# A change to a kernel

A Trainium2 kernel in raw Bass. Each change is traced through the code before it is run; then its result is given, and at the end why.

## The inputs

From the reference program:

~~~python
kernel_name = 'mk_prb_d4_jaxref_r8_1f27cb'
~~~

The reference program's inputs, by name, type and shape:

~~~text
L0_attn_hidden_states: float32 [8, 256, 128]
L0_attn_Wq: float32 [128, 128]
L0_attn_Wk: float32 [128, 128]
L0_attn_Wv: float32 [128, 128]
L0_attn_Wlr: float32 [32, 128]
L0_attn_Wg: float32 [128, 128]
L0_attn_Wo: float32 [128, 128]
L0_attn_cq: float32 [128, 4]
L0_attn_ck: float32 [128, 4]
L0_attn_cv: float32 [128, 4]
L0_attn_W_in_init: float32 [1, 4, 16, 8]
L0_attn_W_out_init: float32 [1, 4, 16, 8]
L0_attn_ln_g: float32 [8]
L0_attn_ln_b: float32 [8]
L0_ffn_ternary_weight: int32 [128, 128]
L0_ffn_bias: float32 [128]
L0_ffn_act_scale: float32 []
L1_attn_W_DQ: float32 [64, 8]
L1_attn_W_UQ: float32 [8, 64]
L1_attn_W_DKV: float32 [128, 8]
L1_attn_W_UKV: float32 [16, 128]
L1_attn_W_QR: float32 [64, 8]
L1_attn_W_KR: float32 [64, 8]
L1_attn_W_O: float32 [8, 8]
L1_attn_q_norm_w: float32 [8]
L1_attn_k_norm_w: float32 [8]
L1_ffn_gate_w: float32 [8, 128]
L1_ffn_expert_w1: float32 [8, 128, 256]
L1_ffn_expert_w2: float32 [8, 256, 128]
L1_ffn_ln_gamma: float32 [128]
L1_ffn_ln_beta: float32 [128]
L2_attn_wq: float32 [128, 128]
L2_attn_wk: float32 [128, 128]
L2_attn_wv: float32 [128, 128]
L2_attn_wo: float32 [128, 128]
L2_attn_bo: float32 [128]
L2_ffn_Wg: float32 [16, 128]
L2_ffn_bg: float32 [16]
L2_ffn_Wgu: float32 [16, 128, 256]
L2_ffn_bgu: float32 [16, 256]
L2_ffn_Wd: float32 [16, 128, 128]
L2_ffn_bd: float32 [16, 128]
L3_attn_g1: float32 [128]
L3_attn_b1: float32 [128]
L3_attn_Wa: float32 [128, 128]
L3_attn_ba: float32 [128]
L3_attn_Wb: float32 [128, 128]
L3_attn_bb: float32 [128]
L3_attn_Wc: float32 [128, 128]
L3_attn_bc: float32 [128]
L3_attn_g2: float32 [128]
L3_attn_b2: float32 [128]
L3_attn_W1: float32 [128, 512]
L3_attn_bm1: float32 [512]
L3_attn_W2: float32 [512, 128]
L3_attn_bm2: float32 [128]
L3_ffn_w_gate: float32 [352, 128]
L3_ffn_w_up: float32 [352, 128]
L3_ffn_w_down: float32 [128, 352]
~~~

## The kernel

This version passes the check below. Parts that the changes do not touch are left out, as marked.

~~~python
import math
from contextlib import ExitStack
import concourse.bass as bass
from concourse import mybir
ALU = mybir.AluOpType
ACT = mybir.ActivationFunctionType
AX = mybir.AxisListType
F32 = mybir.dt.float32
BF16 = mybir.dt.bfloat16
F32R = mybir.dt.float32r
I32 = mybir.dt.int32
B, L, D = 8, 256, 128
H = 16
HD = D // H
P = 128
NT = B * L // P
TPB = L // P
N = B * L
CH = 512
# ... lines 20 to 22 left out
def rep(ap, axis, n):
    shape = list(ap.shape)
    return ap.unsqueeze(axis).to_broadcast(shape[:axis] + [n] + shape[axis:])
# ... lines 26 to 33 left out
        self.engine, self.semaphore, self.base, self.turn, self.count = engine, semaphore, 0, 0, 0
# ... lines 35 to 39 left out
    def then(self, instruction):
        self.mark(instruction)
        self.settle()
    def enter(self, i, per_turn):
        self.base, self.count, self.turn, self.per_turn = self.base + self.count, 0, i * per_turn, per_turn
    def leave(self, turns):
        assert self.count == self.per_turn, (self.count, self.per_turn)
        self.base, self.count, self.turn = self.base + turns * self.per_turn, 0, 0
# ... lines 48 to 54 left out
        self.eye16 = self.keep("eye16", [P, P], BF16)
# ... lines 56 to 58 left out
    def sem(self, name):
        self.sems.append(self.nc.alloc_semaphore(name=name))
        return self.sems[-1]
# ... lines 62 to 105 left out
def layer_norm(core, name, src, dst, dstT, eps, gain=None, shift=None, ready=None, loads=(), zero=()):
    nc = core.nc
    with ExitStack() as local:
        def sb(n, shape, dtype=F32):
            return local.enter_context(nc.sbuf_tensor(f"{name}_{n}", shape, dtype))
# ... lines 111 to 170 left out
CK = 16
NCK = L // CK
DI = 4
# ... lines 174 to 177 left out
HH = H // 2
# ... lines 179 to 182 left out
        def sb(n, shape, dtype=F32):
            return local.enter_context(core.nc.sbuf_tensor(f"l0_{n}", shape, dtype))
        self.core, self.weights_dram = core, weights_dram
# ... lines 186 to 188 left out
        self.weights = sb("weights", [D, SLOTS, 48])
        self.taps, self.tap_last = sb("taps", [P, 3, TAPS]), sb("tap_last", [P, 3])
        self.first = sb("first", [P, 2, DI])
        self.ln_g, self.ln_b = sb("ln_g", [P, HD]), sb("ln_b", [P, HD])
        self.rows = [sb(f"rows{j}", [P, NCK, B, 2, CK]) for j in range(3)]
# ... lines 194 to 224 left out
        order.then(pool.affine_select(out=self.norm_back[:, :, :], in_=self.norm_back[:, :, :], compare_op=ALU.not_equal, fill=1.0,
                                      base=0, pattern=[[-H, B], [-1, H], [0, HD]], channel_multiplier=1))
# ... lines 227 to 231 left out
        for at in range(4):
# ... lines 233 to 235 left out
        order.then(pool.affine_select(out=self.token_sel[:, :, :, :], in_=self.token_sel[:, :, :, :], compare_op=ALU.not_equal,
                                      fill=1.0, base=0, pattern=[[-64, 2], [-1, HH], [-HH, 8]], channel_multiplier=1))
# ... lines 238 to 243 left out
        order.then(pool.affine_select(out=self.later[:, :], in_=self.later[:, :], compare_op=ALU.is_gt, fill=0.0,
                                      base=0, pattern=[[-1, P]], channel_multiplier=1))
        for sign, base in ((1, 0), (-1, CK - 1)):
# ... lines 247 to 249 left out
        for j, weights in enumerate((self.w_in, self.w_out)):
# ... lines 251 to 263 left out
def l0_project(core, fast):
    nc = core.nc
    BANKS = 4
    SETS = 8
    with ExitStack() as local:
        def sb(n, shape):
            return local.enter_context(nc.sbuf_tensor(f"l0p_{n}", shape, F32))
# ... lines 271 to 281 left out
        v_ready, silued, squared, summed = (core.sem(f"l0p_{n}") for n in ("v_ready", "silued", "squared", "summed"))
# ... lines 283 to 476 left out
def l0_scan(core, fast):
# ... lines 478 to 480 left out
    SET = 2 * STATE
    RATE_IN, RATE_OUT = 0, 1
    with ExitStack() as local:
        def sb(n, shape):
            return local.enter_context(nc.sbuf_tensor(f"l0s_{n}", shape, F32))
# ... lines 486 to 489 left out
        SETS = ("own", "out", "in")
# ... lines 491 to 510 left out
        def sem(n):
            return core.sem(f"l0s_{n}")
        drawn = sem("drawn")
        scored, down, exped, ready = ({n: sem(f"{n}_{x}") for n in SETS} for x in ("scored", "down", "exped", "ready"))
# ... lines 515 to 528 left out
        with nc.Block() as block:
            @block.tensor
            def _(pe):
# ... lines 532 to 543 left out
                def add(first, count, toks, c, shares):
                    for g in range(2):
                        for b4 in range(4):
                            rows = slice(32 * b4, 32 * b4 + 32)
                            sums = w_ps[:, b4, first * SET:(first + count) * SET].rearrange("p (w g s) -> p w g s", w=count, g=2)
# ... lines 549 to 616 left out
            def _(act):
                def exponent(n, c, part=slice(0, 2 * SET), scale=1.0):
                    act.wait_ge(down[n], c + 1)
                    nc.scalar.activation(exp_ps[n][:, part], shifted[n][:, part], ACT.Exp, scale=scale).then_inc(exped[n], 1)
# ... lines 621 to 670 left out
            def _(dve):
                order = Order(dve, dve_order)
                def lower(n, c, size, part=slice(0, 2)):
                    dve.wait_ge(scored[n], c + 1)
                    cols = slice(part.start * SET, part.stop * SET)
                    tops = top[n][:, cols.start // size:cols.stop // size]
# ... lines 677 to 690 left out
                def mask(weights, which):
                    sums = w_ps[:, :, which * SET:(which + 1) * SET].rearrange("p b (g s) -> p b g s", g=2)
                    return nc.vector.tensor_tensor(weights[:, :, :, :].rearrange("p g b s -> p b g s"), sums,
                                                   rep(rep(fast.w_mask[:, :, :].rearrange("p h i -> p (h i)"), 1, 2), 1, 4), ALU.mult)
# ... lines 695 to 728 left out
def l0_finish(core, fast, w_gate_dram, w_out_dram, ternary_dram, bias_dram, act_scale_dram):
# ... lines 730 to 734 left out
    BANKS, PER_BANK = 4, NCK // 4
    with ExitStack() as local:
        def sb(n, shape, dtype=F32):
            return local.enter_context(nc.sbuf_tensor(f"l0f_{n}", shape, dtype))
# ... lines 739 to 751 left out
        heads = ps("heads", [D, BANKS, PER_BANK, 2, 4, CK])
# ... lines 753 to 762 left out
        with nc.Block() as block:
# ... lines 764 to 813 left out
            def _(dve):
# ... lines 815 to 847 left out
                for bank in range(BANKS):
                    dve.wait_ge(spread, bank + 1)
# ... lines 850 to 860 left out
MASKED = -1e30
E1, F1 = 8, 256
G1 = E1 + 2 * D
class Route:
    PARTS = 4
    def __init__(self, core, local, stage, experts, choices, columns, drams):
        def sb(n, shape, dtype=F32):
            return local.enter_context(core.nc.sbuf_tensor(f"{stage}r_{n}", shape, dtype))
        self.core, self.experts, self.choices = core, experts, choices
        self.tiles = NT * choices + experts - 1
        self.rows_dram, self.done_dram = drams
        self.sent = [sb(f"sent{i}", [P, NT, columns]) for i in range(choices)]
        self.xn = self.sent[0][:, :, 0:D]
        self.rows = sb("rows", [P, self.tiles, columns])
        self.ranks, self.carry = sb("ranks", [P, experts]), sb("carry", [P, experts, NT])
        self.before, self.all = sb("before", [P, P]), sb("all", [P, P])
# ... lines 877 to 883 left out
        self.at, self.slot = sb("at", [P, choices, NT]), [sb(f"slot{i}", [P, NT], I32) for i in range(choices)]
# ... lines 885 to 893 left out
    def zero(self):
# ... lines 895 to 897 left out
        pool.iota(self.rows[:, :, D:D + 1].bitcast(I32), [[P, self.tiles], [1, 1]], base=N * self.choices,
                  channel_multiplier=1).then_inc(self.blank, 1)
# ... lines 900 to 911 left out
        pool.affine_select(out=self.before[:, :], in_=self.before[:, :], compare_op=ALU.is_gt, fill=0.0, base=0,
                           pattern=[[1, P]], channel_multiplier=-1).then_inc(self.drawn, 1)
# ... lines 914 to 935 left out
    def count(self, pe, earlier, totals):
        nc = self.core.nc
        pe.wait_ge(self.picked, 1)
        hits = self.any_hit[:, :, :].rearrange("p t e -> p (t e)")
        nc.tensor.matmul(earlier, self.before[:, :], hits, start=True, stop=True)
        nc.tensor.matmul(totals, self.all[:, :], hits, start=True, stop=True).then_inc(self.counted, 1)
# ... lines 942 to 957 left out
    def place(self, order, earlier):
# ... lines 959 to 961 left out
        for i in range(self.choices):
            order.then(nc.vector.tensor_tensor(self.over[:, 0:NT, :], self.spare[:, :, :], self.hit[i][:, :, :], ALU.mult))
            order.then(nc.vector.tensor_reduce(self.at[:, i, :], self.over[:, 0:NT, :], AX.X, ALU.add))
            nc.vector.tensor_copy(self.slot[i][:, :], self.at[:, i, :]).then_inc(self.placed, 1)
# ... lines 966 to 971 left out
    def spread_rows(self, i, tiles):
        pool = self.core.nc.gpsimd
        pool.wait_ge(self.placed, i + 1)
        pool.wait_ge(self.blanked, 16)
        for t in tiles:
            pool.indirect_dma_start(self.rows_dram, bass.IndirectOffsetOnAxis(ap=self.slot[i][:, t:t + 1], axis=0),
                                    self.sent[i][:, t, :], None).then_inc(self.spread, 16)
    def fetch_rows(self, sp):
        sp.wait_ge(self.spread, 16 * NT * self.choices)
        rows = self.rows_dram.rearrange("(t p) d -> p t d", p=P)
# ... lines 982 to 997 left out
class Latent:
    def __init__(self, core, local):
        def sb(n, shape, dtype=F32):
            return local.enter_context(core.nc.sbuf_tensor(f"l1_{n}", shape, dtype))
# ... lines 1002 to 1009 left out
        self.causal = sb("causal", [P, 4, P], BF16)
    def stage_values(self, core, b, i, staged):
        for t in range(TPB):
            v = self.va[:, bass.ds(b * TPB + t, 1), 0:D].rearrange("p o (h d) -> p (o h) d", d=HD)
            core.nc.gpsimd.tensor_copy(self.v_of[i][:, t, :, 0:HD], v).then_inc(staged, 1)
    def rows_of(self, b):
        return self.qkT[:, :, bass.ds(b * L, L)]
def l1_project(core, lat, loads, wo, router):
    nc = core.nc
    with ExitStack() as local:
        def sb(n, shape, dtype=F32):
            return local.enter_context(nc.sbuf_tensor(f"l1p_{n}", shape, dtype))
# ... lines 1022 to 1034 left out
        first = [ps(f"first{i}", [P, G1]) for i in range(2)]
        second = [ps(f"second{i}", [P, 2 * D]) for i in range(2)]
# ... lines 1037 to 1042 left out
        squared, summed, rooted = core.sem("l1p_squared"), core.sem("l1p_summed"), core.sem("l1p_rooted")
# ... lines 1044 to 1050 left out
        with nc.Block() as block:
# ... lines 1052 to 1058 left out
            def _(pool):
# ... lines 1060 to 1063 left out
                order.then(nc.gpsimd.affine_select(out=quad_of[:, :, :], in_=quad_of[:, :, :], compare_op=ALU.is_ge, fill=0.0,
                                                   base=0, pattern=[[128, 4], [-32, H]], channel_multiplier=1))
                order.mark(nc.gpsimd.affine_select(out=quad_of[:, :, :], in_=quad_of[:, :, :], compare_op=ALU.is_ge, fill=0.0,
                                                   base=31, pattern=[[-128, 4], [32, H]], channel_multiplier=-1))
                sums = lat.w_ctx[:, :, D:D + H]
                order.settle()
                nc.gpsimd.affine_select(out=sums, in_=sums, compare_op=ALU.not_equal, fill=1.0,
                                        base=-HD, pattern=[[128, 4], [-32, H]], channel_multiplier=1).then_inc(masks, 1)
                order.then(nc.gpsimd.memset(set_out[:, :, :, :, :, :, :].rearrange("p a b g j c d -> p (a b g j c d)"), 0.0))
                for which, copies in enumerate((((0, 1), (2, 3)), ((0, 2), (1, 3)))):
                    for half in range(2):
                        for copy in copies[half]:
                            part = set_out[:, which, half, :, :, copy, :]
                            last = nc.gpsimd.affine_select(out=part, in_=part, compare_op=ALU.not_equal, fill=1.0, base=0,
                                                           pattern=[[-4 * HD, 4], [-HD, 4], [-1, HD]], channel_multiplier=1)
                            order.mark(last) if (which, copy) != (1, 3) else last.then_inc(maps_drawn, 1)
                order.then(nc.gpsimd.memset(lat.causal[:, :, :], 0.0))
                order.mark(nc.gpsimd.affine_select(out=lat.causal[:, :, :], in_=lat.causal[:, :, :], compare_op=ALU.is_ge,
                                                   fill=MASKED, base=0, pattern=[[0, 4], [-1, P]], channel_multiplier=1))
# ... lines 1083 to 1087 left out
                for c in range(NC):
# ... lines 1089 to 1092 left out
                    nc.gpsimd.tensor_tensor(k, k, lat.va[:, rows, D:2 * D], ALU.add).then_inc(k_ready, 1)
                    if c == 0:
                        lat.stage_values(core, 0, 0, first_staged)
                    if c == 1:
                        pool.wait_ge(first_high, 1)
                        rest(nc.gpsimd, lat.low[0][:, :, :], lat.rows_of(0), lat.high[0][:, :, :]).then_inc(first_staged, 1)
            @block.tensor
            def _(pe):
# ... lines 1101 to 1107 left out
                def turn(at):
                    which, chunk = TURNS[at]
                    pe.wait_ge((q_ready, k_ready)[which], chunk + 1)
                    if at >= 2:
                        pe.wait_ge(turned_taken, at - 1)
# ... lines 1113 to 1116 left out
                for t in range(NT):
# ... lines 1118 to 1120 left out
                    nc.tensor.matmul(first[t % 2][:, :], tile, wide[:, 0:G1], start=True, stop=True).then_inc(first_made, 1)
                    if t >= 2:
                        pe.wait_ge(second_taken, t - 1)
                    nc.tensor.matmul(second[t % 2][:, :], tile, wide[:, G1:G1 + 2 * D], start=True, stop=True).then_inc(second_made, 1)
# ... lines 1125 to 1127 left out
            def _(act):
                def take(at):
                    which, chunk = TURNS[at]
                    act.wait_ge(turned_made, at + 1)
                    nc.scalar.copy(lat.qkT[:, which, chunk * CH:(chunk + 1) * CH], turned[at % 2][:, :]).then_inc(turned_taken, 1)
                    if TURNS[at] == (1, 0):
                        act.wait_ge(turned_taken, at + 1)
                        nc.scalar.activation(lat.high[0][:, :, :], lat.rows_of(0), ACT.Identity).then_inc(first_high, 1)
                def root(c):
                    rows = slice(c * TPC, (c + 1) * TPC)
                    act.wait_ge(summed, c + 1)
                    nc.scalar.activation(rms[:, rows, :], rms[:, rows, :], ACT.Sqrt, bias=eps_col[:, :], scale=1.0 / HD).then_inc(rooted, 1)
                for t in range(NT):
                    act.wait_ge(first_made, t + 1)
                    nc.scalar.copy(lat.qk[:, t, :], first[t % 2][:, :]).then_inc(first_taken, 1)
                    if t % TPC == TPC - 1:
                        rows = slice(t - TPC + 1, t + 1)
                        act.wait_ge(first_taken, t + 1)
                        nc.scalar.activation(square[:, rows, :], lat.qk[:, rows, 0:2 * D], ACT.Square).then_inc(squared, 1)
# ... lines 1147 to 1157 left out
            def _(dve):
# ... lines 1159 to 1164 left out
                for m, at in enumerate(starts):
                    block_diagonal = wide[:, at:at + D].rearrange("p (h d) -> p h d", d=HD)
# ... lines 1167 to 1169 left out
                for g in range(4):
                    order.mark(nc.vector.tensor_tensor(lat.w_ctx[:, g, 0:D].rearrange("p (h o) -> p h o", o=HD),
# ... lines 1172 to 1175 left out
                def scale(c):
# ... lines 1177 to 1179 left out
                    for j in range(c * TPC, (c + 1) * TPC):
                        qk = lat.qk[:, j, 0:2 * D].rearrange("p (h d) -> p h d", d=HD)
# ... lines 1182 to 1184 left out
                    q = lat.qk[:, rows, 0:D]
                    nc.vector.tensor_tensor(q, q, rep(gain[:, 0:D], 1, TPC), ALU.mult).then_inc(q_ready, 1)
                for t in range(NT):
                    dve.wait_ge(second_made, t + 1)
                    nc.vector.tensor_copy(lat.va[:, t, :], second[t % 2][:, :]).then_inc(second_taken, 1)
                    if t % TPC == TPC - 1:
# ... lines 1191 to 1193 left out
                        nc.vector.tensor_reduce(rms[:, rows, :], square[:, rows, :].rearrange("p t (h d) -> p t h d", d=HD),
                                                AX.X, ALU.add).then_inc(summed, 1)
# ... lines 1196 to 1202 left out
def l1_attention(core, lat, route, experts):
    nc = core.nc
    GROUPS = 4 * B
    AHEAD = 5
    RING = 3
    WIDE = 3 * P
    with ExitStack() as local:
        def sb(n, shape, dtype=F32):
            return local.enter_context(nc.sbuf_tensor(f"l1a_{n}", shape, dtype))
        def ps(n, shape):
            return local.enter_context(nc.psum_tensor(f"l1a_{n}", shape, F32))
        v_of, causal = lat.v_of, lat.causal
        q_rows, k_rows = ([sb(f"{n}{i}", [P, 4, L], F32R) for i in range(RING)] for n in ("q_rows", "k_rows"))
        weights = [sb(f"weights{i}", [P, 2, WIDE]) for i in range(4)]
        tops = [sb(f"tops{i}", [P, H, 3]) for i in range(2)]
# ... lines 1218 to 1223 stand in the diff
        ctx_ps, side = ps("ctx_ps", [P, CH]), ps("side", [P, CH])
        earlier, totals = ctx_ps[:, L:L + NT * E1], ctx_ps[:, L + NT * E1:L + 2 * NT * E1]
        out_ps = side[:, 0:TPB * (D + H)].rearrange("p (t d) -> p t d", t=TPB)
        halved, low_ready, v_staged = core.sem("l1a_halved"), core.sem("l1a_low_ready"), core.sem("l1a_v_staged")
        rows_made, rows_taken = core.sem("l1a_rows_made"), core.sem("l1a_rows_taken")
        picks_drawn, picks_ready, wide_zeroed = core.sem("l1a_picks_drawn"), core.sem("l1a_picks_ready"), core.sem("l1a_wide_zeroed")
# ... lines 1230 to 1241 stand in the diff
                experts.load_affine(sp)
                sp.wait_ge(route.tiled, 1)
                for j in range(Experts.HELD):
                    experts.load(sp, route, j)
                route.fetch_rows(sp)
            @block.gpsimd
            def _(pool):
                order = Order(pool, pool_order)
                def take_rest(b):
                    pool.wait_ge(halved, b)
                    rest(nc.gpsimd, lat.low[b % 2][:, :, :], lat.rows_of(b), lat.high[b % 2][:, :, :]).then_inc(low_ready, 1)
                nc.gpsimd.memset(top_wide[:, :, :, :].bitcast(F32), 0.0).then_inc(wide_zeroed, 1)
                order.then(nc.gpsimd.memset(pick_rows[:, :], 0.0))
                take_rest(1)
                for j in range(4):
                    for at in (0, 4):
                        order.then(nc.gpsimd.affine_select(out=pick_rows[:, :], in_=pick_rows[:, :], compare_op=ALU.not_equal, fill=1.0,
# ... lines 1259 to 1271 stand in the diff
                    which = r // 2
                    if b and r == 0:
                        pe.wait_ge(low_ready, b)
                    for n in range(2):
                        g = r % 2 * 2 + n
                        nc.tensor.matmul(bank[:, n * L:(n + 1) * L], lat.set_out[:, which, 0, g, :], lat.high[b % 2][:, which, :],
                                         start=True, stop=False)
                        last = nc.tensor.matmul(bank[:, n * L:(n + 1) * L], lat.set_out[:, which, 1, g, :], lat.low[b % 2][:, which, :],
                                                start=False, stop=True)
                    last.then_inc(rows_made, 1)
# ... lines 1282 to 1300 stand in the diff
                    if k:
                        pe.wait_ge(exped, 2 * k + s - 1)
                    if g == 0 and s == 0:
                        pe.wait_ge(tops_kept, b + 1)
                    def second(a):
                        rows = row_tile(2 * s + a)
                        nc.tensor.matmul(by_key[:, 2 * s + a, 0:P], kk[rows, g, P:L], q[rows, g, P:L], start=True, stop=False, skip_group_check=True)
                    def first(a):
                        rows = row_tile(2 * s + a)
# ... lines 1310 to 1338 stand in the diff
                            key_second(a)
# ... lines 1340 to 1352 stand in the diff
                        pe.wait_ge(ctx_taken, k)
                    if b and g == 0:
                        pe.wait_ge(v_staged, 2 * b)
                    for t in range(TPB):
                        for j in range(4):
                            w = weights[(2 * k + j // 2) % 4][:, j % 2, :]
                            last = nc.tensor.matmul(ctx_ps[row_tile(j), t * P:L], v_of[b % 2][:, t, 4 * g + j, :],
                                                    w[:, P:WIDE] if t == 0 else w[:, 0:P], start=t == 0, stop=t == TPB - 1, skip_group_check=True)
                    last.then_inc(summed, 1)
                def turn_tops(b):
                    pe.wait_ge(tops_low, b + 1)
                    for n, tile in enumerate((1, 0, 1)):
                        last = nc.tensor.transpose(side[:, n * P:(n + 1) * P], top_wide[:, tile, :, :].rearrange("p j c -> p (j c)").bitcast(F32),
                                                   core.eye[:, :])
                    last.then_inc(tops_turned, 1)
                def project(b):
# ... lines 1369 to 1371 left out
                    for tile in range(TPB):
                        for g in range(4):
                            last = nc.tensor.matmul(out_ps[:, tile, :], ctx_sb[b % 2][:, g, tile * P:(tile + 1) * P],
                                                    lat.w_ctx[:, g, :], start=g == 0, stop=g == 3)
# ... lines 1376 to 1393 stand in the diff
                for k in range(GROUPS):
# ... lines 1395 to 1402 stand in the diff
                                pe.wait_ge(rows_taken, k + 9)
                            else:
                                pe.wait_ge(rows_taken, GROUPS)
                            if b:
                                pe.wait_ge(out_taken, b)
                            turn_tops(b + 1)
                    elif later < B:
                        if g == 0:
                            pe.wait_ge(tops_kept, b + 1)
                        pe.wait_ge(rows_taken, k + 9)
                        if g == 2 and b:
# ... lines 1414 to 1419 stand in the diff
                        project(b - 1)
                    if g == 3 and later < B:
                        pe.wait_ge(tops_kept, b + 2)
                        set_rows_out(later, r, side)
                sums(GROUPS - 1)
                project(B - 1)
            @block.scalar
            def _(act):
                def take_rows(b, r, bank):
                    act.wait_ge(rows_made, 4 * b + r + 1)
                    groups = slice(r % 2 * 2, r % 2 * 2 + 2)
                    out = (q_rows, k_rows)[r // 2][b % RING][:, groups, :].rearrange("p g l -> p (g l)")
                    nc.scalar.activation(out, bank[:, :], ACT.Identity).then_inc(rows_taken, 1)
                def halve(b):
                    if b >= 2:
                        act.wait_ge(rows_made, 4 * (b - 1))
                    nc.scalar.activation(lat.high[b % 2][:, :, :], lat.rows_of(b), ACT.Identity).then_inc(halved, 1)
                def exponent(k, s):
                    at = 2 * k + s
                    act.wait_ge(key_made, at + 1)
                    if at >= 4:
                        act.wait_ge(summed, (at - 4) // 2 + 1)
                    nc.scalar.activation(weights[at % 4][:, :, :], by_key[:, 2 * s:2 * s + 2, 0:WIDE], ACT.Exp).then_inc(exped, 1)
                def round_tops(b):
# ... lines 1444 to 1446 left out
                    for tile in range(TPB):
                        last = nc.scalar.activation(top_wide[:, tile, :, 0:4], tops[b % 2][:, :, 2 - tile].rearrange("p (g j) -> p j g", j=4),
                                                    ACT.Identity, scale=-1.0)
                    last.then_inc(tops_high, 1)
                def take_ctx(k):
                    b, g = divmod(k, 4)
                    act.wait_ge(summed, k + 1)
                    nc.scalar.copy(ctx_sb[b % 2][:, g, :], ctx_ps[:, 0:L]).then_inc(ctx_taken, 1)
                halve(1)
                for r in range(4):
                    take_rows(0, r, by_key[:, r, :])
                halve(2)
# ... lines 1459 to 1465 stand in the diff
                    b, g = divmod(k, 4)
                    later, r = rounds_of(k)
                    exponent(k, 0)
                    if g == 3:
                        if b + 1 < B:
                            round_tops(b + 1)
                    elif later < B:
# ... lines 1473 to 1481 stand in the diff
            @block.vector
            def _(dve):
                order = Order(dve, dve_order)
                def find_tops(k, s):
# ... lines 1486 to 1492 stand in the diff
                    dve.wait_ge(topped, 8 * (b + 1))
                    nc.vector.tensor_tensor(top[:, :, 1], top[:, :, 0], top[:, :, 1], ALU.max).then_inc(tops_ready, 1)
                    dve.wait_ge(tops_high, b + 1)
# ... lines 1496 to 1499 left out
                def keep_tops(b):
                    dve.wait_ge(tops_turned, b + 1)
                    nc.vector.tensor_copy(topT[b % 2][:, :], side[:, 0:WIDE]).then_inc(tops_kept, 1)
                def finish(b):
# ... lines 1504 to 1508 left out
                                                       rep(rsum[:, tile, :], 2, HD), ALU.mult)
                        order.mark(last) if tile == 0 else last.then_inc(out_taken, 1)
                    dve.wait_ge(out_taken, b + 1)
# ... lines 1512 to 1517 stand in the diff
                    find_tops(k, 1)
                join_tops(0)
                find_tops(4, 0)
                find_tops(4, 1)
                keep_tops(0)
                for k in range(GROUPS):
                    b, g = divmod(k, 4)
                    if g == 3 and b + 1 < B:
                        join_tops(b + 1)
# ... lines 1527 to 1532 stand in the diff
                        route.start_tiles(order, totals)
                        route.place(order, earlier)
                    if k == 1:
# ... lines 1536 to 1541 stand in the diff
    def __init__(self, core, local, tiles, w1_dram, w2_dram, gamma_dram, beta_dram):
        def sb(n, shape):
            return local.enter_context(core.nc.sbuf_tensor(f"l1e_{n}", shape, F32))
        self.drams = w1_dram, w2_dram, gamma_dram, beta_dram
# ... lines 1546 to 1553 left out
    def load(self, sp, route, j):
        w1_dram, w2_dram = self.drams[:2]
        at, arrived = j % self.HELD, self.w_in if j < self.HELD else self.later_in[j - self.HELD]
        e = bass.ds(sp.value_load(route.expert[0:1, j:j + 1], min_val=0, max_val=E1 - 1), 1)
        sp.dma_start(self.w1[:, at, :], w1_dram[e].rearrange("o d f -> d (o f)")).then_inc(arrived, 16)
        sp.dma_start(self.w2[:, at, :, :], w2_dram[e].rearrange("o (k p) d -> p (o k) d", p=P)).then_inc(arrived, 16)
    def wait(self, pe, j):
        if j == 0:
            pe.wait_ge(self.w_in, 32 * self.HELD)
        elif j >= self.HELD:
            pe.wait_ge(self.later_in[j - self.HELD], 32)
def l1_experts(core, lat, route, experts):
    nc = core.nc
    HALVES = F1 // P
    T, HELD = route.tiles, Experts.HELD
    with ExitStack() as local:
        def sb(n, shape, dtype=F32):
            return local.enter_context(nc.sbuf_tensor(f"l1e_{n}", shape, dtype))
# ... lines 1572 to 1584 left out
        shifted, exped = core.sem("l1e_shifted"), core.sem("l1e_exped")
# ... lines 1586 to 1593 left out
        with nc.Block() as block:
# ... lines 1595 to 1647 left out
            def _(act):
                act.wait_ge(shifted, 1)
                nc.scalar.activation(expd[:, :, :], expd[:, :, :], ACT.Exp).then_inc(exped, 1)
# ... lines 1651 to 1664 left out
            def _(dve):
# ... lines 1666 to 1668 left out
                def take_rows(j):
                    dve.wait_ge(turned_made, j + 1)
                    if j >= 3:
                        dve.wait_ge(upped, j - 2)
                    nc.vector.tensor_copy(rowsT[j % 3][:, :], turned[j % 2][:, 0:P]).then_inc(turned_taken, 1)
                take_rows(0)
                take_rows(1)
                dve.wait_ge(exped, 1)
# ... lines 1677 to 1707 left out
                for part in near:
                    count = part.stop - part.start
# ... lines 1710 to 1721 left out
        def sb(n, shape, dtype=F32):
            return local.enter_context(core.nc.sbuf_tensor(f"l2_{n}", shape, dtype))
# ... lines 1724 to 1727 left out
class Gated:
    HELD = 20
    def __init__(self, core, local, tiles, wgu_dram, wd_dram):
        def sb(n, shape, dtype=F32):
            return local.enter_context(core.nc.sbuf_tensor(f"l2e_{n}", shape, dtype))
# ... lines 1733 to 1739 left out
    def load(self, sp, route, j):
        wgu_dram, wd_dram = self.drams
        at, arrived = j % self.HELD, self.w_in if j < self.HELD else self.later_in[j - self.HELD]
        e = bass.ds(sp.value_load(route.expert[0:1, j:j + 1], min_val=0, max_val=E2 - 1), 1)
        sp.dma_start(self.wgu[:, at, :], wgu_dram[e].rearrange("o d f -> d (o f)")).then_inc(arrived, 16)
        sp.dma_start(self.wd[:, at, :], wd_dram[e].rearrange("o f d -> f (o d)")).then_inc(arrived, 16)
# ... lines 1746 to 1754 left out
def l2_attention(core, lin, loads, route, gated):
# ... lines 1756 to 1758 left out
    EARLY = 9
    with ExitStack() as local:
        def sb(n, shape, dtype=F32):
            return local.enter_context(nc.sbuf_tensor(f"l2a_{n}", shape, dtype))
# ... lines 1763 to 1772 left out
        q_made, q_cut, q_exped, q_done = (core.sem(f"l2a_q_{n}") for n in ("made", "cut", "exped", "done"))
        t_made, t_cut, t_exped, t_done = (core.sem(f"l2a_t_{n}") for n in ("made", "cut", "exped", "done"))
        v_taken, summed = core.sem("l2a_v_taken"), core.sem("l2a_summed")
        with ExitStack() as first_half, nc.Block() as block:
            work = [first_half.enter_context(nc.psum_tensor(f"l2a_work{i}", [P, TPB, CH], F32)) for i in range(2)]
            s_ps = first_half.enter_context(nc.psum_tensor("l2a_s", [D, B // 2, 2, L], F32))
            logits_ps = work[1][:, 1, 0:NT * E2]
            earlier, totals = s_ps[:, B // 2 - 1, 0, :], s_ps[:, B // 2 - 1, 1, :]
# ... lines 1781 to 1786 left out
            def _(pool):
                nc.gpsimd.iota(gated.index[:, :], [[1, 1]], base=0, channel_multiplier=1).then_inc(indexed, 1)
# ... lines 1789 to 1795 left out
            def _(pe):
# ... lines 1797 to 1808 left out
                def sums(b):
                    pe.wait_ge(t_done, b + 1)
                    if b == B - 2:
                        pe.wait_ge(route.placed, 2)
                    for t in range(TPB):
                        last = nc.tensor.matmul(s_ps[:, b // 2, b % 2, 0:D + 1], k[:, b * TPB + t, :], v[:, b * TPB + t, :],
                                                start=t == 0, stop=t == TPB - 1)
                    last.then_inc(summed, 1)
# ... lines 1817 to 1830 left out
            def _(act):
                for c in range(NC):
                    rows = slice(c * TPC, (c + 1) * TPC)
                    nc.scalar.copy(route.sent[1][:, rows, 0:D], route.sent[0][:, rows, 0:D]).then_inc(xn_copied, 1)
# ... lines 1835 to 1844 left out
            def _(dve):
# ... lines 1846 to 1854 left out
                def give_shares():
# ... lines 1856 to 1860 left out
                    for i in range(2):
                        nc.vector.tensor_scalar_mul(route.sent[i][:, :, D + 1], share[i][:, :], 1.0 / ALPHA).then_inc(shared, 1)
# ... lines 1863 to 1902 left out
                for b in range(B):
                    dve.wait_ge(summed, 2 * (b // 2 + 1))
# ... lines 1905 to 1911 left out
        with ExitStack() as second_half, nc.Block() as block:
# ... lines 1913 to 1917 left out
            side = [ps(f"side{i}", [P, CH]) for i in range(2)]
# ... lines 1919 to 1937 left out
            def _(pe):
# ... lines 1939 to 1962 left out
                nc.tensor.transpose(side[1][0:2 * E2, 0:F2], bgu[:, :, :].rearrange("p e j -> p (e j)"), core.eye[:, :]).then_inc(bias_turned, 1)
# ... lines 1964 to 2022 left out
def l2_experts(core, route, gated):
    nc = core.nc
    TOP = ALPHA * CLAMP / (1.0 + math.exp(-ALPHA * CLAMP))
    T, HELD = route.tiles, Gated.HELD
    with ExitStack() as local:
        def sb(n, shape, dtype=F32):
            return local.enter_context(nc.sbuf_tensor(f"l2e_{n}", shape, dtype))
# ... lines 2030 to 2040 left out
        with nc.Block() as block:
# ... lines 2042 to 2097 left out
            def _(dve):
                order = Order(dve, dve_order)
                def take_rows(j):
                    dve.wait_ge(turned_made, j + 1)
                    if j >= 3:
                        dve.wait_ge(up_made, j - 2)
                    nc.vector.tensor_copy(rowsT[j % 3][:, :], turned[j % 2][:, 0:P]).then_inc(turned_taken, 1)
# ... lines 2105 to 2145 left out
        def sb(n, shape, dtype=F32):
            return local.enter_context(nc.sbuf_tensor(f"l3r_{n}", shape, dtype))
# ... lines 2148 to 2199 left out
def l3_mlp(core, hT, y, loads, four):
    nc = core.nc
    with ExitStack() as local:
        def sb(n, shape, dtype=F32):
            return local.enter_context(nc.sbuf_tensor(f"l3m_{n}", shape, dtype))
# ... lines 2205 to 2207 left out
        down = [local.enter_context(nc.psum_tensor(f"l3m_down{i}", [P, TPC, D], F32)) for i in range(2)]
# ... lines 2209 to 2261 left out
    order.then(nc.vector.tensor_reduce(scale, source, AX.X, ALU.max, apply_absolute_value=True))
# ... lines 2263 to 2265 left out
def fp4_levels(nc, order, source, inv, level, grain, last=True):
# ... lines 2267 to 2272 left out
class Four:
    def __init__(self, core, local, w_gate_dram, w_up_dram, w_down_dram):
        def sb(n, shape, dtype=F32):
            return local.enter_context(core.nc.sbuf_tensor(f"l3q_{n}", shape, dtype))
        self.core, self.drams = core, (w_gate_dram, w_up_dram, w_down_dram)
# ... lines 2278 to 2280 left out
        self.weights = sb("weights", [P, WB, BLK])
        self.wlevel, self.wgrain = sb("wlevel", [P, WB, BLK]), sb("wgrain", [P, WB, BLK])
        self.wscale, self.winv = sb("wscale", [P, WB]), sb("winv", [P, WB])
        self.rows = [self.weights[:, i * KT3 * XB:(i + 1) * KT3 * XB, :] for i in range(2)]
        self.down_rows = self.weights[:, 2 * KT3 * XB:, :]
        (self.loaded, self.zeroed, self.order, self.ready, self.turned, self.taken) = (
            core.sem(f"l3q_{n}") for n in ("loaded", "zeroed", "order", "ready", "turned", "taken"))
# ... lines 2288 to 2296 left out
    def round(self, dve):
        nc, order = self.core.nc, Order(dve, self.order)
        dve.wait_ge(self.loaded, 16 * 7)
        weights, level = self.weights[:, :, :], self.wlevel[:, :, :]
# ... lines 2301 to 2309 left out
        for bank, part in zip(banks, self.rows):
# ... lines 2311 to 2326 left out
def l3_fp4(core, four, out_dram):
    nc = core.nc
    gate_upT, downT, xlevel, xscale = four.gate_upT, four.downT, four.xlevel, four.xscale
    with ExitStack() as local:
        def sb(n, shape, dtype=F32):
            return local.enter_context(nc.sbuf_tensor(f"l3t_{n}", shape, dtype))
# ... lines 2333 to 2343 left out
        with ExitStack() as second_half, nc.Block() as block:
# ... lines 2345 to 2378 left out
            def _(pe):
# ... lines 2380 to 2392 left out
                def back(b, i):
# ... lines 2394 to 2472 left out
            for n, shape in (("rows", (tiles * P, columns)), ("done", (choices * N + tiles * P, D)))]
def build(nc, io, out_dram):
    with ExitStack() as stack:
        core = Core(nc, stack)
# ... lines 2477 to 2565 left out
~~~

## The check

Each version is built for the chip and then run in the instruction-level simulator with its race detector on. The run must end, and the outputs must be finite and agree with the reference within bounds. A version can fail by a data race, a semaphore race, a deadlock, NaN or inf, wrong values, a read of memory that it has not written, or a refusal by the build. The simulator fills memory that was never written with NaN and refuses most reads of bytes that still belong to an earlier tile. The race detector takes semaphore waits and drains, with what follows from them, as order. Queue order serves between TensorE's matmuls and transposes, except in the row-tile case below; on another engine it does not order a compute instruction's write after an earlier compute instruction's read, whatever the distance. It also counts as data races, when nothing orders them, two engines on one PSUM bank and 32-partition quadrant, reads included; two matmuls from different row tiles of one tiling mode into one bank and quadrant; and two Pool instructions in which different Q7 cores both read or both write the same 16 partitions, the cores being counted from each operand's start partition. A wait on an engine's compute instruction covers its earlier compute instructions. Most reads of SBUF or PSUM bytes last written under another tensor's name are refused, padding included.

## Change 1, to the kernel above

~~~diff
--- before.py
+++ after.py
@@ -1218,6 +1218,7 @@
         top_wide = sb("top_wide", [P, TPB, 4, 32], F32R)
         topT = [sb(f"topT{i}", [P, WIDE], F32R) for i in range(2)]
         pick_rows, pick_top = sb("pick_rows", [P, 4]), sb("pick_top", [P, 4, P], F32R)
+        cap = sb("cap", [P, P])
         ctx_sb = [sb(f"ctx{i}", [P, 4, L]) for i in range(2)]
         rsum, part = sb("rsum", [P, TPB, H]), sb("part", [P, TPB, D])
         by_query, by_key = ps("by_query", [P, 2, CH]), ps("by_key", [P, 4, CH])
@@ -1230,12 +1231,19 @@
         query_made, topped, key_made, exped = (core.sem(f"l1a_{n}") for n in ("query_made", "topped", "key_made", "exped"))
         tops_ready, tops_high, tops_low = (core.sem(f"l1a_{n}") for n in ("tops_ready", "tops_high", "tops_low"))
         tops_turned, tops_kept = core.sem("l1a_tops_turned"), core.sem("l1a_tops_kept")
+        cap_drawn, selected, capped = (core.sem(f"l1a_{n}") for n in ("cap_drawn", "selected", "capped"))
         summed, ctx_taken, out_made, out_taken = (core.sem(f"l1a_{n}") for n in ("summed", "ctx_taken", "out_made", "out_taken"))
         dve_order, pool_order = core.sem("l1a_dve_order"), core.sem("l1a_pool_order")
         def rounds_of(k):
             return divmod(k + 2 * 4 + 1, 4)
         def row_tile(j):
             return slice(32 * j, 32 * j + 32)
+        pairs = (by_query[:, :, :], by_key[:, 0:2, :], by_key[:, 2:4, :])
+        EARLY = 2 * AHEAD
+        def pair_of(unit):
+            return pairs[unit % 3] if unit < EARLY else pairs[0]
+        def own_keys(at):
+            return weights[at % 4][:, :, 0:L].rearrange("p a (t q) -> p a t q", q=P)
         with nc.Block() as block:
             @block.sync
             def _(sp):
@@ -1259,13 +1267,25 @@
                                                            base=-32 * j - at, pattern=[[-1, 4]], channel_multiplier=1))
                 pool.nop().then_inc(picks_drawn, 1)
                 take_rest(2)
+                order.then(nc.gpsimd.memset(cap[:, :], 3.0e38))
+                nc.gpsimd.affine_select(out=cap[:, :], in_=cap[:, :], compare_op=ALU.is_ge, fill=0.0, base=0, pattern=[[1, P]],
+                                        channel_multiplier=-1).then_inc(cap_drawn, 1)
                 lat.stage_values(core, 1, 1, v_staged)
-                for b in range(2, B):
-                    if b + 1 < B:
-                        take_rest(b + 1)
-                    pool.wait_ge(summed, 4 * (b - 1))
-                    lat.stage_values(core, b, b % 2, v_staged)
-                    route.spread_rows(0, range((b - 2) * NT // (B - 2), (b - 1) * NT // (B - 2)))
+                sent = 0
+                for k in range(GROUPS):
+                    b, g = divmod(k, 4)
+                    at = 2 * k
+                    pool.wait_ge(exped, at + 1)
+                    nc.gpsimd.affine_select(out=own_keys(at), in_=own_keys(at), compare_op=ALU.is_ge, fill=0.0, base=0,
+                                            pattern=[[0, 2], [0, TPB], [1, P]], channel_multiplier=-1).then_inc(selected, 1)
+                    if g == 2 and (k + 10) // 4 < B:
+                        take_rest((k + 10) // 4)
+                    elif k >= 4 and sent < NT:
+                        route.spread_rows(0, range(sent, sent + 1))
+                        sent += 1
+                    if g == 1 and 1 <= b and b + 1 < B:
+                        pool.wait_ge(summed, 4 * b)
+                        lat.stage_values(core, b + 1, (b + 1) % 2, v_staged)
             @block.tensor
             def _(pe):
                 def set_rows_out(b, r, bank):
@@ -1282,19 +1302,23 @@
                 def of_queries(k, s):
                     b, g = divmod(k, 4)
                     q, kk = q_rows[b % RING], k_rows[b % RING]
-                    pe.wait_ge(topped, 2 * k + s)
+                    unit = 2 * k + s
+                    bank = pair_of(unit)
+                    back = 3 if unit < EARLY else 1
+                    if unit >= back:
+                        pe.wait_ge(topped, unit - back + 1)
                     if g == 0 and s == 0:
                         pe.wait_ge(rows_taken, 4 * (b + 1))
+                    def mask(a):
+                        nc.tensor.matmul(bank[:, a, P:WIDE], core.eye16[:, :], causal[:, 0:2, :], start=True, stop=False,
+                                         skip_group_check=True)
                     def second(a):
                         rows = row_tile(2 * (1 - s) + a)
-                        nc.tensor.matmul(by_query[:, a, 0:L], q[rows, g, P:L], kk[rows, g, :], start=True, stop=False, skip_group_check=True)
+                        nc.tensor.matmul(bank[:, a, 0:L], q[rows, g, P:L], kk[rows, g, :], start=False, stop=False, skip_group_check=True)
                     def first(a):
                         rows = row_tile(2 * (1 - s) + a)
-                        nc.tensor.matmul(by_query[:, a, L:WIDE], q[rows, g, 0:P], kk[rows, g, 0:P], start=False, stop=False, skip_group_check=True)
-                    def mask(a):
-                        return nc.tensor.matmul(by_query[:, a, P:WIDE], core.eye16[:, :], causal[:, 0:2, :], start=False, stop=True,
-                                                skip_group_check=True)
-                    return second, first, mask
+                        return nc.tensor.matmul(bank[:, a, L:WIDE], q[rows, g, 0:P], kk[rows, g, 0:P], start=False, stop=True, skip_group_check=True)
+                    return mask, second, first
                 def of_keys(k, s):
                     b, g = divmod(k, 4)
                     q, kk = q_rows[b % RING], k_rows[b % RING]
@@ -1310,29 +1334,27 @@
                         nc.tensor.matmul(by_key[:, 2 * s + a, P:WIDE], kk[rows, g, 0:P], q[rows, g, :], start=False, stop=False, skip_group_check=True)
                     def lower(a):
                         rows = row_tile(2 * s + a)
-                        nc.tensor.matmul(by_key[:, 2 * s + a, 0:WIDE], pick_top[rows, g, :], topT[b % 2][rows, :], start=False, stop=False,
-                                         skip_group_check=True)
-                    def mask(a):
-                        return nc.tensor.matmul(by_key[:, 2 * s + a, 0:L], causal[:, 0, :], rep(core.eye16[:, :], 1, 2), start=False, stop=True,
+                        return nc.tensor.matmul(by_key[:, 2 * s + a, 0:WIDE], pick_top[rows, g, :], topT[b % 2][rows, :], start=False, stop=True,
                                                 skip_group_check=True)
-                    return second, first, lower, mask
+                    return second, first, lower
                 def only_queries(k, s):
                     for write in of_queries(k, s):
                         for a in range(2):
                             last = write(a)
                     last.then_inc(query_made, 1)
                 def step(k, s):
-                    key_second, key_first, key_lower, key_mask = of_keys(k, s)
                     if k + AHEAD < GROUPS:
-                        query_second, query_first, query_mask = of_queries(k + AHEAD, s)
+                        query_mask, query_second, query_first = of_queries(k + AHEAD, s)
+                        for a in range(2):
+                            query_mask(a)
+                    key_second, key_first, key_lower = of_keys(k, s)
+                    if k + AHEAD < GROUPS:
                         for a in range(2):
                             key_second(a)
                             query_second(a)
                         for a in range(2):
                             key_first(a)
-                            query_first(a)
-                        for a in range(2):
-                            last = query_mask(a)
+                            last = query_first(a)
                         last.then_inc(query_made, 1)
                     else:
                         for a in range(2):
@@ -1340,13 +1362,12 @@
                         for a in range(2):
                             key_first(a)
                     for a in range(2):
-                        key_lower(a)
-                    for a in range(2):
-                        last = key_mask(a)
+                        last = key_lower(a)
                     last.then_inc(key_made, 1)
                 def sums(k):
                     b, g = divmod(k, 4)
-                    pe.wait_ge(exped, 2 * k + 2)
+                    pe.wait_ge(selected, k + 1)
+                    pe.wait_ge(capped, k + 1)
                     if k == 0:
                         pe.wait_ge(route.placed, 1)
                     else:
@@ -1376,18 +1397,13 @@
                     last.then_inc(out_made, 1)
                 for r in range(4):
                     set_rows_out(0, r, by_key[:, r, :])
-                only_queries(0, 0)
-                only_queries(0, 1)
-                for r in range(4):
-                    pe.wait_ge(rows_taken, r + 1)
-                    set_rows_out(1, r, by_key[:, r, :])
-                route.count(pe, earlier, totals)
-                for k in range(1, 4):
-                    for s in range(2):
-                        only_queries(k, s)
-                set_rows_out(2, 0, side)
-                for s in range(2):
-                    only_queries(4, s)
+                for unit in range(EARLY):
+                    only_queries(unit // 2, unit % 2)
+                    if unit == 2:
+                        route.count(pe, earlier, totals)
+                    if 3 <= unit < 8:
+                        pe.wait_ge(rows_taken, unit + 1)
+                        set_rows_out(1 + (unit - 3) // 4, (unit - 3) % 4, side)
                 pe.wait_ge(rows_taken, 9)
                 turn_tops(0)
                 pe.wait_ge(picks_ready, 1)
@@ -1395,8 +1411,6 @@
                     b, g = divmod(k, 4)
                     later, r = rounds_of(k)
                     step(k, 0)
-                    if k:
-                        sums(k - 1)
                     if g == 3:
                         if b + 1 < B:
                             if later < B + 1 and k + 8 < GROUPS:
@@ -1414,6 +1428,8 @@
                             pe.wait_ge(out_taken, b)
                         set_rows_out(later, r, side)
                     step(k, 1)
+                    if k:
+                        sums(k - 1)
                     if g == 1 and b:
                         pe.wait_ge(rows_taken, min(k + 10, GROUPS))
                         pe.wait_ge(tops_kept, b + 1)
@@ -1459,7 +1475,7 @@
                 act.wait_ge(picks_drawn, 1)
                 nc.scalar.activation(pick_top[:, :, :], rep(pick_rows[:, :], 2, P), ACT.Identity).then_inc(picks_ready, 1)
                 for r in range(4):
-                    take_rows(1, r, by_key[:, r, :])
+                    take_rows(1, r, side)
                 take_rows(2, 0, side)
                 round_tops(0)
                 for k in range(GROUPS):
@@ -1473,9 +1489,9 @@
                         take_rows(later, r, side)
                     if g == 2 and (k + 10) // 4 < B:
                         halve((k + 10) // 4)
+                    exponent(k, 1)
                     if k:
                         take_ctx(k - 1)
-                    exponent(k, 1)
                     if g == 3 and later < B:
                         take_rows(later, r, side)
                 take_ctx(GROUPS - 1)
@@ -1486,7 +1502,7 @@
                     b, g = divmod(k, 4)
                     heads = slice(4 * g + 2 * (1 - s), 4 * g + 2 * (1 - s) + 2)
                     dve.wait_ge(query_made, 2 * k + s + 1)
-                    nc.vector.tensor_reduce(tops[b % 2][:, heads, :], by_query[:, :, 0:WIDE].rearrange("p a (r k) -> p a r k", k=P),
+                    nc.vector.tensor_reduce(tops[b % 2][:, heads, :], pair_of(2 * k + s)[:, :, 0:WIDE].rearrange("p a (r k) -> p a r k", k=P),
                                             AX.X, ALU.max).then_inc(topped, 1)
                 def join_tops(b):
                     top = tops[b % 2]
@@ -1512,6 +1528,12 @@
                     order.settle()
                     rows = core.x[:, b * TPB:(b + 1) * TPB, :]
                     nc.vector.tensor_tensor(rows, rows, part[:, :, :], ALU.add)
+                def cap_late(k):
+                    at = 2 * k + 1
+                    if k == 0:
+                        dve.wait_ge(cap_drawn, 1)
+                    dve.wait_ge(exped, at + 1)
+                    nc.vector.tensor_tensor(own_keys(at), own_keys(at), rep(rep(cap[:, :], 1, TPB), 1, 2), ALU.min).then_inc(capped, 1)
                 route.pick(order, lat.qk[:, :, 2 * D:2 * D + E1])
                 for k in range(4):
                     find_tops(k, 0)
@@ -1527,6 +1549,8 @@
                     for s in range(2):
                         if k + AHEAD < GROUPS:
                             find_tops(k + AHEAD, s)
+                        if s == 0 and k:
+                            cap_late(k - 1)
                         if g == 3 and s == 0 and b + 1 < B:
                             keep_tops(b + 1)
                     if k == 0:
@@ -1536,6 +1560,7 @@
                         route.name_tiles(order)
                     if g == 1 and b:
                         finish(b - 1)
+                cap_late(GROUPS - 1)
                 finish(B - 1)
 class Experts:
     HELD = 10
~~~

### Trace

1. Hunks in order.
   - A new SBUF tile `cap` [P, P], F32, 512 bytes per partition.
   - Semaphores `cap_drawn`, `selected`, `capped`; helpers `pairs`, `EARLY` = 10, `pair_of`, `own_keys` (columns 0:256 of a weights slot).
   - Pool: `cap` is drawn; a 32-trip loop selects even weights slots and re-times `take_rest`, `spread_rows`, `stage_values`.
   - PE: `of_queries` puts the mask first and rotates three bank pairs; `of_keys` loses its mask; `step` is reordered; `sums` waits on `selected` and `capped`; rows of batch 1 go through `side`; `sums(k - 1)` moves after `step(k, 1)`.
   - ACT: `take_rows(1, r, side)`; `take_ctx(k - 1)` moves after `exponent(k, 1)`.
   - DVE: `find_tops` reads `pair_of`; `cap_late` takes a min on odd weights slots.

2. Written-bits of the query banks. `mask(a)` has `start=True` on 128:384. The Trainium skill's PSUM page says this clears the whole 2 KiB bank's bits and then sets those of the written columns. `second` on 0:256 overwrites 0:128 (clear) and adds on 128:256; `first` adds on 256:384. The diagonal blocks are 128:256 and 256:384, both masked, and DVE reads 0:384, all written. In the key bank, `second` starts on 0:128, `first` overwrites 128:384 and `lower` adds over 0:384. Both sums are complete.

3. Row tiles. Within one bank of a query unit, `second` and `first` use the same row tile 2(1-s)+a; the mask uses all 128 rows, a different mode. In key banks all three matmuls use tile 2s+a. Unit 0 (tiles 2, 3) and unit 3 (tiles 0, 1) share `by_query`, but unit 3 waits `topped` >= 1, which follows unit 0's matmuls and its DVE read. No conflicting pair is unordered.

4. Early rotation. Units 0..9 use pairs 0,1,2,0,1,2,0,1,2,0. Does unit 1 overwrite `by_key` banks that ACT still reads? Unit 0 waits `rows_taken` >= 4, so all four `take_rows(0, r)` are done. Unit 9 waits `topped` >= 7, and unit 6 was the last on its pair. Unit 10 uses pair 0 with back 1: `topped` >= 10, so unit 9 has been read. Can `step(0, 0)` write `by_key` while DVE reads unit 7 or 8 there? `of_keys` waits `tops_kept` >= 1, and `keep_tops(0)` is issued after `find_tops(4, 1)`; a wait on an engine's compute instruction covers its earlier compute instructions. Closed.

5. Rows through `side`. Units 3..7 issue (1,0), (1,1), (1,2), (1,3), (2,0), waiting `rows_taken` 4, 5, 6, 7, 8. ACT takes the same order from `side`. Unit 8 needs batch 1: `rows_taken` >= 8 is met after (1,3). `turn_tops(0)` waits for 9. Unit 7 needs `low_ready` >= 2: Pool's `take_rest(2)` needs `halved` 2, and `halve(2)` needs `rows_made` 4. None of these waits on PE past unit 7. DVE's `join_tops(0)` needs `tops_high`, which ACT gives after row 9, issued before PE reaches `turn_tops(0)`. `route.count` after unit 2 needs `picked`, and `route.pick` is first on DVE. No cycle at the start.

6. Mask geometry. Weights columns 0:128 are keys 1 by queries 1, columns 128:256 are keys 0 by queries 0, and 256:384 is fully allowed. `own_keys` covers exactly the first two. Pattern `[[0, 2], [0, TPB], [1, P]]` with multiplier -1 keeps query >= key. The removed matmul gave causal[query, key], zero for query >= key: the same set. `cap` holds 3e38 there and 0 elsewhere. The min zeroes masked entries and leaves others, which are about 1 or less after the top is subtracted.
   Could an unmasked exponent overflow? q is RMS-normalised with `scale=1.0 / HD` over 8 values, and so is k before `lat.va[:, rows, D:2 * D]` is added to it, so scores stay modest unless the gain or that addend is huge; their values are left out.

7. Operands. `cap` broadcast twice is [P, 2, 2, 128], equal to `own_keys`. DVE `tensor_tensor` then has three free dimensions, all SBUF, all starting at partition 0. Pool's select touches SBUF only, with the same start partition for input and output, so each core keeps its own partitions. `cap`'s memset is settled by `order.then` before its select, and DVE waits `cap_drawn` before its first read. 3.0e38 is below the fp32 maximum.

8. Weights slots, trip k. ACT writes slots 2k and 2k+1 mod 4. Pool waits `exped` >= 2k+1, DVE waits >= 2k+2. PE's `sums(k)` waits `selected` and `capped` >= k+1; those imply both exponents, including columns 256:384. ACT's rewrite at 2k+4 waits `summed` >= k+1, which follows the Pool and DVE edits. At k = 31, `cap_late(GROUPS - 1)` brings `capped` to 32, while Pool's 32 trips bring `selected` to 32. Each new semaphore has one incrementing engine.

9. Is there a cycle in the loop? Take k = 5. PE `step(5, 0)` waits `topped` 20 (DVE trip 4) and `exped` 9. DVE trip 5 does unit 20, then `cap_late(4)`, needing `exped` 10 from ACT trip 4. ACT's `exponent(5, 1)` needs `summed` 4, from PE trip 4. PE `sums(4)` after `step(5, 1)` needs `capped` 5, `selected` 5, `ctx_taken` 4 and `v_staged` 2. ACT gave `take_ctx(3)` in trip 4, needing `summed` 4, already issued.
   At k = 7, `join_tops(2)` needs ACT's `round_tops(2)` after `exponent(7, 0)`; PE gives that in `step(7, 0)` before `turn_tops(2)`. `keep_tops(2)` follows `cap_late(6)`, which needs only `exped` 14. `finish(0)` at k = 5 follows `project(0)`, and neither needs a later cap. No cycle.

10. Pool. Trip 5 waits `summed` >= 4 before staging batch 2 into `v_of[0]`, last read by `sums(3)`; PE can give that, since trips 0..3 have already selected. `sums(8)` needs `v_staged` 4: two from batch 1 and two from trip 5. `take_rest` runs at k = 2, 6, 10, 14, 18 for batches 3..7, each after ACT's `halve` in the same trip; `set_rows_out(3, 0)` at k = 3 then finds `low_ready` 3. Sends fall on k = 4, 5, 7, 8, 9, 11, 12, 13, 15, 16, 17, 19, 20, 21, 22, 23: sixteen, equal to NT, so `fetch_rows` ends.
    Do earlier sends lose the order that `summed` 4 gave? At k = 4, `exped` 9 follows `step(4, 0)`, which waited `topped` 18, set after DVE trip 1 including `name_tiles`; `placed` is waited too.

11. Moved reads. `sums(0)` still waits `placed` before starting in the `ctx_ps` bank that DVE reads. `take_ctx` only becomes later, and PE waits `ctx_taken` before rewriting. `q_rows` of batch b is overwritten from a round issued after `step(4b + 3, 1)`, as its `rows_made` wait shows. The totals of SBUF and of semaphores cannot be formed; growth is 512 bytes and three semaphores.

12. No fault was found. The riskiest new access is the early query units in `by_key`, closed at the far end by `tops_kept` >= 1; next is the in-place edit of weights on two engines, closed by `selected` and `capped` before `sums`. What remains is builder limits in left-out lines and the size of unmasked exponents. The forecast is a pass.

Verdict before the run: it passes the check (chance of passing: 84 in 100).

### Result

The version passed the check. It also gave the right result on a Trainium2 chip.

## Why change 1 passed

A near version failed with a data race:

~~~text
RaceCondition: Single-core race (core 0)
READ(l1a_cap) without proper synchronization with prior op WRITE(l1a_cap) which is Pool instruction #243, but this READ is only synchronized with Pool instructions through #241.
Prior Instruction I-4958 :  PL Memset out=[dt.float32@l1a_cap_set:[[128, 128], [1, 128]]] mode=Const constant=2137108966 
Current Instruction I-4959 :  PL TensorScalarAffineSelect out=[dt.float32@l1a_cap_set:[[128, 128], [1, 128]]] in=[R[Pool_zero], dt.float32@l1a_cap_set:[[128, 128], [1, 128]]] base=0 pattern=[[1, 128]] channel_multiplier=-1 compare_op=AluOpType.is_ge fill_value=nan  update:S[l1a_cap_drawn]++1
~~~

From that version to this one:

~~~diff
--- before.py
+++ after.py
@@ -1268,5 +1268,5 @@
                 pool.nop().then_inc(picks_drawn, 1)
                 take_rest(2)
-                nc.gpsimd.memset(cap[:, :], 3.0e38)
+                order.then(nc.gpsimd.memset(cap[:, :], 3.0e38))
                 nc.gpsimd.affine_select(out=cap[:, :], in_=cap[:, :], compare_op=ALU.is_ge, fill=0.0, base=0, pattern=[[1, P]],
                                         channel_multiplier=-1).then_inc(cap_drawn, 1)
~~~

The change holds where it could most easily have broken: the drawing of `cap` on Pool. The `memset` and the in-place `affine_select` are consecutive Pool instructions on the same tile. `order.then(nc.gpsimd.memset(cap[:, :], 3.0e38))` marks the memset and settles, so the select starts only after the fill has completed. DVE then waits `cap_drawn` before its first min.

The near version issues the memset bare. Its message names the pair: I-4958, the `Memset` on `l1a_cap`, and I-4959, the `TensorScalarAffineSelect` that reads it, synchronized only through Pool #241 while the memset is #243. The rule comes from the check and the message: on Pool, queue order alone does not order a read after an earlier write; a semaphore wait does.

The other risks close in the code. The in-place edits of `weights` are gated by `exped` before and by `selected` and `capped` before `sums`. Early query units in `by_key` wait `rows_taken` >= 4 at the start, and `tops_kept` >= 1 stands before the key matmuls return there.

The trace in hindsight. The forecast was right. Step 7 decided it on the line that separates the two versions: "`cap`'s memset is settled by `order.then` before its select". Steps 4 and 8 close the bank rotation and the weights slots.

Step 9 recounts correctly in "ACT's `exponent(5, 1)` needs `summed` 4": there `at` is 11, so (11 - 4) // 2 + 1 = 4, and PE trip 4 issues `sums(3)`, which brings `summed` to 4. No step of the trace was found false. Sixteen sends in step 10 also recount correctly.

Step 6 rested on left-out values for the size of unmasked exponents; the passing run and the chip result settle that doubt for these inputs, as they do step 12's builder limits.

To carry over. When a change adds a Pool fill followed by an in-place select on the same tile, check that a semaphore wait or an explicit drain stands between the two, since Pool queue order does not order that read after the write.
